# Double-buffered exponent tile in the softmax, with the Vector engine's mask and shift steps moved ahead of the transpose

A Trainium2 kernel in raw Bass, reviewed for correctness before it was run.

## The reference

~~~python
import numpy as np
import jax
import jax.numpy as jnp
def _softmax(x, axis=-1):
    return jax.nn.softmax(x, axis=axis)
def _gelu(x):
    return jax.nn.gelu(x, approximate=True)
def _silu(x):
    return jax.nn.silu(x)
def _sigmoid(x):
    return jax.nn.sigmoid(x)
def _layernorm(x, axis=-1, eps=1e-05):
    m = jnp.mean(x, axis=axis, keepdims=True)
    v = jnp.var(x, axis=axis, keepdims=True)
    return (x - m) / jnp.sqrt(v + eps)
def _scatter_add(tgt, idx, src, axis=0):
    return tgt.at[idx].add(src)
def _segment_sum(src, seg, n):
    return jax.ops.segment_sum(src, seg, n)
kernel_name = 'mk_adj_resnorm_d2_adj_r2_d81ae5'
def setup_inputs(seed: int=0):
    np.random.seed(seed)
    _w = jnp.asarray
    def _rec_inputs():
        import jax
        import jax.numpy as jnp
        _gk = jax.random.key(seed)
        x = -0.000125 + 0.9999 * jax.random.normal(jax.random.fold_in(_gk, 1), (128, 64, 512), jnp.float32)
        _w = (1.0 + jnp.arange(64, dtype=jnp.float32)) ** (-0.5)
        _w = _w / _w.mean()
        _pij = jnp.clip(0.125 * _w[:, None] * _w[None, :], 0.0, 1.0)
        _a = jax.random.uniform(jax.random.fold_in(_gk, 2), (64, 64)) < _pij
        adj = _a.astype(jnp.int32)
        return (x, adj)
    x, adj = _rec_inputs()
    def _L0_gnn_setup():
        import jax, jax.numpy as jnp
        import numpy as np
        B, N, E, H = (64, 256, 512, 16)
        DH = E // H
        key = jax.random.key(seed)
        ks = jax.random.split(key, 5)
        x = jax.random.normal(ks[0], (B, N, E), dtype=jnp.float32)
        Wqkv = jax.random.normal(ks[1], (E, 3 * E), dtype=jnp.float32) * 0.02
        bqkv = jnp.zeros((3 * E,), dtype=jnp.float32)
        Wproj = jax.random.normal(ks[2], (E, E), dtype=jnp.float32) * 0.02
        bproj = jnp.zeros((E,), dtype=jnp.float32)
        adj = jax.random.randint(ks[3], (N, N), 0, 2, dtype=jnp.int32)
        return {'x': x, 'Wqkv': Wqkv, 'bqkv': bqkv, 'Wproj': Wproj, 'bproj': bproj, 'adj': adj}
    _L0_gnn_all = _L0_gnn_setup()
    _L0_gnn_in = {k: v for k, v in _L0_gnn_all.items() if k in ('Wqkv', 'bqkv', 'Wproj', 'bproj')}
    del _L0_gnn_all
    def _L1_gnn_setup():
        import jax, jax.numpy as jnp
        import numpy as np
        B, N, E, H = (64, 256, 512, 16)
        DH = E // H
        key = jax.random.key(seed)
        ks = jax.random.split(key, 5)
        x = jax.random.normal(ks[0], (B, N, E), dtype=jnp.float32)
        Wqkv = jax.random.normal(ks[1], (E, 3 * E), dtype=jnp.float32) * 0.02
        bqkv = jnp.zeros((3 * E,), dtype=jnp.float32)
        Wproj = jax.random.normal(ks[2], (E, E), dtype=jnp.float32) * 0.02
        bproj = jnp.zeros((E,), dtype=jnp.float32)
        adj = jax.random.randint(ks[3], (N, N), 0, 2, dtype=jnp.int32)
        return {'x': x, 'Wqkv': Wqkv, 'bqkv': bqkv, 'Wproj': Wproj, 'bproj': bproj, 'adj': adj}
    _L1_gnn_all = _L1_gnn_setup()
    _L1_gnn_in = {k: v for k, v in _L1_gnn_all.items() if k in ('Wqkv', 'bqkv', 'Wproj', 'bproj')}
    del _L1_gnn_all
    return {'x': x, 'adj': adj, 'L0_gnn_Wqkv': _L0_gnn_in['Wqkv'], 'L0_gnn_bqkv': _L0_gnn_in['bqkv'], 'L0_gnn_Wproj': _L0_gnn_in['Wproj'], 'L0_gnn_bproj': _L0_gnn_in['bproj'], 'L1_gnn_Wqkv': _L1_gnn_in['Wqkv'], 'L1_gnn_bqkv': _L1_gnn_in['bqkv'], 'L1_gnn_Wproj': _L1_gnn_in['Wproj'], 'L1_gnn_bproj': _L1_gnn_in['bproj']}
def reference(x, adj, L0_gnn_Wqkv, L0_gnn_bqkv, L0_gnn_Wproj, L0_gnn_bproj, L1_gnn_Wqkv, L1_gnn_bqkv, L1_gnn_Wproj, L1_gnn_bproj):
    import jax
    import jax.numpy as jnp
    def _L0_gnn_ref(x, Wqkv, bqkv, Wproj, bproj, adj):
        import jax, jax.numpy as jnp
        import numpy as np
        B, N, E, H = (64, 256, 512, 16)
        DH = E // H
        b, n, e = x.shape
        h, dh = (H, e // H)
        qkv = (x @ Wqkv + bqkv).reshape(b, n, 3, h, dh)
        qkv = jnp.transpose(qkv, (2, 0, 3, 1, 4))
        q, k, v = (qkv[0], qkv[1], qkv[2])
        mask = adj + jnp.eye(n, dtype=adj.dtype) > 0
        scale = 1.0 / jnp.sqrt(jnp.asarray(dh, dtype=x.dtype))
        scores = jnp.einsum('bhnd,bhmd->bhnm', q, k) * scale
        scores = jnp.where(mask[None, None], scores, jnp.finfo(scores.dtype).min)
        attn = jax.nn.softmax(scores, axis=-1)
        y = jnp.einsum('bhnm,bhmd->bhnd', attn, v)
        y = jnp.transpose(y, (0, 2, 1, 3)).reshape(b, n, e)
        return y @ Wproj + bproj
    def _L1_gnn_ref(x, Wqkv, bqkv, Wproj, bproj, adj):
        import jax, jax.numpy as jnp
        import numpy as np
        B, N, E, H = (64, 256, 512, 16)
        DH = E // H
        b, n, e = x.shape
        h, dh = (H, e // H)
        qkv = (x @ Wqkv + bqkv).reshape(b, n, 3, h, dh)
        qkv = jnp.transpose(qkv, (2, 0, 3, 1, 4))
        q, k, v = (qkv[0], qkv[1], qkv[2])
        mask = adj + jnp.eye(n, dtype=adj.dtype) > 0
        scale = 1.0 / jnp.sqrt(jnp.asarray(dh, dtype=x.dtype))
        scores = jnp.einsum('bhnd,bhmd->bhnm', q, k) * scale
        scores = jnp.where(mask[None, None], scores, jnp.finfo(scores.dtype).min)
        attn = jax.nn.softmax(scores, axis=-1)
        y = jnp.einsum('bhnm,bhmd->bhnd', attn, v)
        y = jnp.transpose(y, (0, 2, 1, 3)).reshape(b, n, e)
        return y @ Wproj + bproj
    x = _layernorm(x + _L0_gnn_ref(x, L0_gnn_Wqkv, L0_gnn_bqkv, L0_gnn_Wproj, L0_gnn_bproj, adj), axis=-1)
    x = _layernorm(x + _L1_gnn_ref(x, L1_gnn_Wqkv, L1_gnn_bqkv, L1_gnn_Wproj, L1_gnn_bproj, adj), axis=-1)
    return x
_drawn_inputs = setup_inputs
def setup_inputs(seed=0):
    import zlib
    import numpy as np
    out = dict(_drawn_inputs(seed))
    spreads = {'L0_gnn_bqkv': (0.0, 0.1),
     'L0_gnn_bproj': (0.0, 0.1),
     'L1_gnn_bqkv': (0.0, 0.1),
     'L1_gnn_bproj': (0.0, 0.1)}
    factors = {}
    for name, (base, spread) in spreads.items():
        noise = np.random.default_rng([zlib.crc32(name.encode()), seed]).standard_normal(out[name].shape)
        drawn = base * np.exp(spread * noise) if base else spread * noise
        out[name] = jnp.asarray(drawn.astype(out[name].dtype))
    for name, factor in factors.items():
        out[name] = (out[name] * factor).astype(out[name].dtype)
    return out
~~~

## The kernel before

This version passed the check below.

~~~python
import numpy as np
import concourse.bass as bass
from concourse import mybir
from contextlib import ExitStack
FP32 = mybir.dt.float32
FP32R = mybir.dt.float32r
INT32 = mybir.dt.int32
ALU = mybir.AluOpType
ACT = mybir.ActivationFunctionType
AX = mybir.AxisListType
GRAPHS, NODES, E, H = 128, 64, 512, 16
DH = E // H
P = 128
LAYERS = 2
Q = 32
PAIRS = GRAPHS * NODES // P
GROUP = 4
TOK = GROUP * P
KT = E // P
HG = P // DH
HALVES = NODES // Q
SLOTS = LAYERS * PAIRS
AHEAD = 2 * GROUP
LOAD = AHEAD + 2
X_RING = 4
UNROLL = 2 * GROUP
LOOPS = PAIRS // UNROLL - 1
TILES = 2 * KT
QKA = [[2], [4], [6], []]
QKM = [[], [], [7], []]
QKB = [[3], [5], [], [TILES, TILES + 1]]
SCALE = float(DH) ** -0.5
EPS = 1e-5
MASKED = 3.0e38
LOADED = 16
def gnn_kernel(nc, x, adj, ident, eye, weights, out):
    ctx = ExitStack()
    with ctx:
        def sb(name, shape, dt=FP32):
            return ctx.enter_context(nc.sbuf_tensor(name, shape, dt))
        def pb(name, shape):
            return ctx.enter_context(nc.psum_tensor(name, shape, FP32))
        def sem(name):
            return ctx.enter_context(nc.semaphore(name))
        hidden = nc.dram_tensor("hidden", [PAIRS * P, E], FP32, kind="Internal").ap()
        sources = [x, hidden]
        targets = [hidden, out]
        w_stage = sb("w_stage", [P, KT, 2 * E])
        wqk_h = sb("wqk_h", [P, KT, 2 * E], FP32R)
        wqk_l = sb("wqk_l", [P, KT, 2 * E], FP32R)
        wv_h = sb("wv_h", [P, KT, E], FP32R)
        wv_l = sb("wv_l", [P, KT, E], FP32R)
        wp_h = sb("wp_h", [P, KT, E], FP32R)
        wp_l = sb("wp_l", [P, KT, E], FP32R)
        b_qk = sb("b_qk", [P, LAYERS, TILES])
        b_v = sb("b_v", [P, LAYERS, E])
        b_p = sb("b_p", [P, LAYERS, E])
        idn = sb("idn", [P, P])
        adj_i = sb("adj_i", [P, NODES], INT32)
        eye_s = sb("eye_s", [P, NODES])
        mask = sb("mask", [P, NODES])
        minus_half = sb("minus_half", [P, 1])
        x_in = [sb(f"x_in{b}", [P, E]) for b in range(4)]
        xt_h = [sb(f"xt_h{b}", [P, KT, TOK], FP32R) for b in range(2)]
        xt_l = [sb(f"xt_l{b}", [P, KT, TOK], FP32R) for b in range(2)]
        q_t = [sb(f"q_t{b}", [P, KT, TOK]) for b in range(2)]
        k_t = [sb(f"k_t{b}", [P, KT, TOK]) for b in range(2)]
        k_x = sb("k_x", [P, KT, HG, P])
        v_s = [sb(f"v_s{b}", [P, E]) for b in range(2)]
        t_s = sb("t_s", [P, H * NODES])
        e_s = sb("e_s", [P, H * NODES])
        p_t = sb("p_t", [P, H, 2, NODES])
        y_h = sb("y_h", [P, E], FP32R)
        y_l = sb("y_l", [P, E], FP32R)
        x_res = [sb(f"x_res{b}", [P, E]) for b in range(2)]
        z_out = [sb(f"z_out{b}", [P, E]) for b in range(2)]
        red = sb("red", [P, H * HALVES])
        red_x = sb("red_x", [P, H * HALVES])
        row_max = sb("row_max", [P, H])
        row_sum = sb("row_sum", [P, H * HALVES])
        row_inv = sb("row_inv", [P, H * HALVES])
        stats = sb("stats", [P, 6])
        mean_var = sb("mean_var", [P, 2])
        var_eps = sb("var_eps", [P, 1])
        minus_mean = sb("minus_mean", [P, 1])
        rstd = sb("rstd", [P, 1])
        ps_s = pb("ps_s", [P, H * NODES])
        ps_qk = [pb(f"ps_qk{b}", [P, TOK]) for b in range(2)]
        ps_v = pb("ps_v", [P, E])
        ps_t = pb("ps_t", [P, KT * P])
        ps_y = pb("ps_y", [P, E])
        ps_z = pb("ps_z", [P, E])
        first_banks = [ps_t, ps_y, ps_z, ps_v]
        ident_in = sem("ident_in")
        const_in = sem("const_in")
        bias_in = sem("bias_in")
        wk_in = sem("wk_in")
        wq_in = sem("wq_in")
        w_rest_in = sem("w_rest_in")
        x_loaded = [sem(f"x_loaded{b}") for b in range(4)]
        res_loaded = [sem(f"res_loaded{b}") for b in range(2)]
        stored = [sem(f"stored{b}") for b in range(2)]
        zeroed = sem("zeroed")
        mask_step = sem("mask_step")
        w_high = sem("w_high")
        wk_low = sem("wk_low")
        wq_low = sem("wq_low")
        wv_low = sem("wv_low")
        wp_low = sem("wp_low")
        qk_done = sem("qk_done")
        v_done = sem("v_done")
        t_done = sem("t_done")
        s_done = sem("s_done")
        pv_done = sem("pv_done")
        proj_done = sem("proj_done")
        qk_kept = sem("qk_kept")
        xh_kept = sem("xh_kept")
        xt_kept = sem("xt_kept")
        kx_built = sem("kx_built")
        v_kept = sem("v_kept")
        masked = sem("masked")
        dve_step = sem("dve_step")
        shifted = sem("shifted")
        exp_done = sem("exp_done")
        inv_ready = sem("inv_ready")
        normed = sem("normed")
        pt_ready = sem("pt_ready")
        yh_kept = sem("yh_kept")
        yl_kept = sem("yl_kept")
        xb_ready = sem("xb_ready")
        z_ready = sem("z_ready")
        var_ready = sem("var_ready")
        pool_step = sem("pool_step")
        out_ready = sem("out_ready")
        V_CREDIT = YL_CREDIT = Z_CREDIT = 1
        SOFTMAX_STEPS = 4
        POOL_STEPS = 3
        W_HIGHS = 4
        Q_COLS, K_COLS = slice(0, E), slice(E, 2 * E)
        class Slot:
            def __init__(self, layer, j, k):
                self.layer, self.j, self.k = layer, j, k
                self.p = k % GROUP
                self.last = not isinstance(j, int) or layer * PAIRS + UNROLL * j + k
                self.fixed = isinstance(j, int)
            def count(self, plus=0, each=1):
                return self.j * (UNROLL * each) + each * (self.layer * PAIRS + self.k + plus)
            def ring(self, plus, size, more=0):
                c = (self.layer * PAIRS + self.k + plus) // size + 1 + more
                return self.j * (UNROLL // size * LOADED) + LOADED * c
            def tiles(self, t):
                g = (self.layer * PAIRS + self.k) // GROUP + 1
                return self.j * (UNROLL // GROUP * TILES) + TILES * g + t + 1
            def tile_pair(self, t):
                return GROUP * (1 + t // TILES) - self.p
            def has(self, plus):
                return not self.fixed or self.count(plus) < SLOTS
            def pair(self, plus):
                m = self.layer * PAIRS + self.k + plus
                if self.fixed:
                    m += UNROLL * self.j
                    return m // PAIRS, (m % PAIRS) * P
                return self.layer, self.j * (UNROLL * P) + (self.k + plus) * P
        def run_slots(eng, slot, between=None, loops=LOOPS):
            for layer in range(LAYERS):
                with eng.Fori(0, loops) as j:
                    for k in range(UNROLL):
                        slot(Slot(layer, j, k))
                for j in range(loops, PAIRS // UNROLL):
                    for k in range(UNROLL):
                        slot(Slot(layer, j, k))
                if between is not None and layer + 1 < LAYERS:
                    between(layer + 1)
        def wait_qk_split(eng, layer):
            eng.wait_ge(wk_low, layer + 1)
            eng.wait_ge(wq_low, layer + 1)
        block = ctx.enter_context(nc.Block())
        passed = sem("passed")
        CONSTS = 3 * LOADED
        @block.sync
        def _(sp):
            def load_x(layer, row, b):
                sp.dma_start(x_in[b][:], sources[layer][bass.ds(row, P), :]).then_inc(x_loaded[b], LOADED)
            def load_w_k(layer):
                w = weights[layer][0].rearrange("(t p) n -> p t n", p=P)
                sp.dma_start(w_stage[:, :, K_COLS], w[:, :, E:2 * E]).then_inc(wk_in, LOADED)
            def load_w_q(layer):
                w = weights[layer][0].rearrange("(t p) n -> p t n", p=P)
                sp.dma_start(w_stage[:, :, Q_COLS], w[:, :, 0:E]).then_inc(wq_in, LOADED)
            def load_w_rest(layer):
                w = weights[layer][0].rearrange("(t p) n -> p t n", p=P)
                wp = weights[layer][2].rearrange("(t p) n -> p t n", p=P)
                sp.dma_start(w_stage[:, :, 0:E], w[:, :, 2 * E:3 * E]).then_inc(w_rest_in, LOADED)
                sp.dma_start(w_stage[:, :, E:2 * E], wp).then_inc(w_rest_in, LOADED)
            sp.sem_inc(stored[0], LOADED)
            sp.sem_inc(stored[1], LOADED)
            sp.dma_start(idn[:], ident).then_inc(ident_in, LOADED)
            for m in range(4):
                load_x(0, m * P, m)
            load_w_k(0)
            for m in range(4, 8):
                sp.wait_ge(t_done, m - 3)
                load_x(0, m * P, m % 4)
            load_w_q(0)
            sp.dma_start(x_res[0][:], sources[0][0:P, :]).then_inc(res_loaded[0], LOADED)
            for m in range(8, LOAD):
                sp.wait_ge(t_done, m - 3)
                load_x(0, m * P, m % 4)
            wait_qk_split(sp, 0)
            load_w_rest(0)
            def slot(s):
                if s.fixed and s.j == LOOPS and s.layer + 1 < LAYERS and s.k == 0:
                    sp.wait_ge(wv_low, s.layer + 1)
                    sp.wait_ge(wp_low, s.layer + 1)
                    load_w_k(s.layer + 1)
                    load_w_q(s.layer + 1)
                if s.has(LOAD):
                    sp.wait_ge(t_done, s.count(LOAD - 3))
                    sp.sem_inc(passed, 1)
                    layer, row = s.pair(LOAD)
                    if layer > 0:
                        sp.wait_ge(stored[s.k % 2], s.ring(LOAD - PAIRS, 2, 1))
                        sp.sem_inc(passed, 1)
                    load_x(layer, row, (s.k + LOAD) % 4)
                if s.has(1):
                    sp.wait_ge(out_ready, s.count(0) + Z_CREDIT)
                    sp.sem_inc(passed, 1)
                    layer, row = s.pair(1)
                    if layer > 0:
                        sp.wait_ge(stored[(s.k + 1) % 2], s.ring(1 - PAIRS, 2, 1))
                        sp.sem_inc(passed, 1)
                    sp.dma_start(x_res[(s.k + 1) % 2][:], sources[layer][bass.ds(row, P), :]
                                 ).then_inc(res_loaded[(s.k + 1) % 2], LOADED)
                sp.wait_ge(out_ready, s.count(1) + Z_CREDIT)
                sp.sem_inc(passed, 1)
                layer, row = s.pair(0)
                sp.dma_start(targets[layer][bass.ds(row, P), :], z_out[s.k % 2][:]
                             ).then_inc(stored[s.k % 2], LOADED)
                if s.fixed and s.j == LOOPS and s.layer + 1 < LAYERS and s.k == GROUP:
                    wait_qk_split(sp, s.layer + 1)
                    load_w_rest(s.layer + 1)
            run_slots(sp, slot, loops=LOOPS - 1)
            for b in range(2):
                sp.wait_ge(stored[b], LOADED * (SLOTS // 2 + 1))
        @block.tensor
        def _(pe):
            def dense(ps, lhs_h, lhs_l, rhs_h, rhs_l):
                for t in range(KT):
                    nc.tensor.matmul(ps, lhs_l(t), rhs_h(t), start=(t == 0), stop=False)
                    nc.tensor.matmul(ps, lhs_h(t), rhs_l(t), start=False, stop=False)
                    last = nc.tensor.matmul(ps, lhs_h(t), rhs_h(t), start=False, stop=(t == KT - 1))
                return last
            def transpose_x(b, ps=ps_t):
                for t in range(KT):
                    last = nc.tensor.transpose(ps[:, t * P:(t + 1) * P], x_in[b][:, t * P:(t + 1) * P], idn[:])
                last.then_inc(t_done, 1)
            def qk_tile(t, par, count):
                par, t = (par + t // TILES) % 2, t % TILES
                c0 = E + t * P if t < KT else (t - KT) * P
                if isinstance(count, int) and count <= 2:
                    pass
                else:
                    pe.wait_ge(qk_kept, count - 2)
                dense(ps_qk[t % 2][:],
                      lambda r: wqk_h[:, r, c0:c0 + P], lambda r: wqk_l[:, r, c0:c0 + P],
                      lambda r: xt_h[par][:, r, :], lambda r: xt_l[par][:, r, :]).then_inc(qk_done, 1)
            def scores(par, p):
                for g in range(KT):
                    for b in range(2):
                        for nh in range(HALVES):
                            r, n0 = Q * (HALVES * b + nh), p * P + b * NODES + nh * Q
                            last = nc.tensor.matmul(
                                ps_s[r:r + Q, g * HG * NODES:(g + 1) * HG * NODES].rearrange("p (h m) -> p h m", h=HG),
                                q_t[par][:, g, n0:n0 + Q], k_x[:, g, :, b * NODES:(b + 1) * NODES],
                                start=True, stop=True)
                last.then_inc(s_done, 1)
            pe.wait_ge(ident_in, LOADED)
            for m in range(AHEAD):
                pe.wait_ge(x_loaded[m % 4], LOADED * (m // 4 + 1))
                if m >= len(first_banks):
                    pe.wait_ge(xt_kept, m + 1 - len(first_banks))
                transpose_x(m % 4, first_banks[m % len(first_banks)])
            pe.wait_ge(xt_kept, GROUP)
            for t in range(TILES):
                if t == 0:
                    pe.wait_ge(wk_low, 1)
                if t == KT:
                    pe.wait_ge(wq_low, 1)
                qk_tile(t, 0, t + 1)
            pe.wait_ge(qk_kept, TILES)
            pe.wait_ge(kx_built, 1)
            scores(0, 0)
            pe.wait_ge(xt_kept, AHEAD)
            qk_tile(TILES, 0, TILES + 1)
            pe.wait_ge(kx_built, 2)
            pe.wait_ge(masked, 1)
            scores(0, 1)
            qk_tile(TILES + 1, 0, TILES + 2)
            def next_tiles(s, tiles):
                for t in tiles:
                    if s.has(s.tile_pair(t)):
                        if t == TILES:
                            pe.wait_ge(xt_kept, s.count(AHEAD + 1))
                            if s.fixed and s.k < GROUP and s.layer + 1 < LAYERS:
                                pe.wait_ge(wk_low, s.layer + 2)
                        if t == KT and s.fixed and s.k > GROUP and s.layer + 1 < LAYERS:
                            pe.wait_ge(wq_low, s.layer + 2)
                        qk_tile(t, 1 - (s.k // GROUP) % 2, s.tiles(t))
            def next_scores(s):
                if s.has(2):
                    if s.p == GROUP - 2:
                        pe.wait_ge(qk_kept, s.tiles(TILES - 1))
                    pe.wait_ge(kx_built, s.count(3))
                    pe.wait_ge(masked, s.count(2))
                    scores(((s.k + 2) // GROUP) % 2, (s.k + 2) % GROUP)
            def slot(s):
                par = (s.k // GROUP) % 2
                next_tiles(s, QKA[s.p])
                if s.k == 0:
                    pe.wait_ge(wv_low, s.layer + 1)
                pe.wait_ge(v_kept, s.count(0) + V_CREDIT)
                tok = slice(s.p * P, s.p * P + P)
                dense(ps_v[:],
                      lambda r: xt_h[par][:, r, tok], lambda r: xt_l[par][:, r, tok],
                      lambda r: wv_h[:, r, :], lambda r: wv_l[:, r, :]).then_inc(v_done, 1)
                next_tiles(s, QKM[s.p])
                if s.has(AHEAD):
                    pe.wait_ge(x_loaded[s.k % 4], s.ring(AHEAD, 4))
                    pe.wait_ge(xt_kept, s.count(AHEAD))
                    transpose_x(s.k % 4)
                if not QKM[s.p]:
                    next_scores(s)
                pe.wait_ge(v_kept, s.count(1) + V_CREDIT)
                pe.wait_ge(pt_ready, s.count(1))
                pe.wait_ge(yl_kept, s.count(0) + YL_CREDIT)
                for g in range(KT):
                    for hh in range(HG):
                        h = HG * g + hh
                        last = nc.tensor.matmul(ps_y[DH * hh:DH * hh + DH, g * P:(g + 1) * P],
                                                v_s[s.k % 2][:, DH * h:DH * h + DH],
                                                p_t[:, h, :, :].rearrange("p b n -> p (b n)"),
                                                start=True, stop=True)
                last.then_inc(pv_done, 1)
                if QKM[s.p]:
                    next_scores(s)
                next_tiles(s, QKB[s.p])
                if s.k == 0:
                    pe.wait_ge(wp_low, s.layer + 1)
                pe.wait_ge(yl_kept, s.count(1) + YL_CREDIT)
                pe.wait_ge(z_ready, s.count(0) + Z_CREDIT)
                dense(ps_z[:],
                      lambda r: y_h[:, r * P:(r + 1) * P], lambda r: y_l[:, r * P:(r + 1) * P],
                      lambda r: wp_h[:, r, :], lambda r: wp_l[:, r, :]).then_inc(proj_done, 1)
            run_slots(pe, slot)
        @block.scalar
        def _(act):
            def keep_qk(t, par, layer, count):
                par, t = (par + t // TILES) % 2, t % TILES
                act.wait_ge(qk_done, count)
                dst = k_t[par][:, t, :] if t < KT else q_t[par][:, t - KT, :]
                nc.scalar.activation(dst, ps_qk[t % 2][:], ACT.Identity,
                                     bias=b_qk[:, layer, t:t + 1]).then_inc(qk_kept, 1)
            def keep_xh(par, p, ps=ps_t):
                nc.scalar.copy(xt_h[par][:, :, p * P:(p + 1) * P],
                               ps[:].rearrange("p (t c) -> p t c", t=KT)).then_inc(xh_kept, 1)
            def build_kx(par, p):
                for hh in range(HG):
                    rows = slice(DH * hh, DH * hh + DH)
                    last = nc.scalar.copy(k_x[rows, :, hh, :], k_t[par][rows, :, p * P:(p + 1) * P])
                last.then_inc(kx_built, 1)
            def exp():
                t = t_s[:].rearrange("p (h c m) -> p h c m", h=H, c=HALVES)
                e = e_s[:].rearrange("p (h c m) -> p h c m", h=H, c=HALVES)
                for b in range(2):
                    for nh in range(HALVES):
                        for mh in range(HALVES):
                            r_n, r_m = Q * (HALVES * b + nh), Q * (HALVES * b + mh)
                            last = nc.scalar.activation(e[r_m:r_m + Q, :, nh, :], t[r_n:r_n + Q, :, mh, :],
                                                        ACT.Exp, scale=SCALE)
                last.then_inc(exp_done, 1)
            def split_w_k(layer):
                act.wait_ge(wk_in, LOADED * (layer + 1))
                nc.scalar.copy(wqk_h[:, :, K_COLS], w_stage[:, :, K_COLS]).then_inc(w_high, 1)
            def split_w_q(layer):
                act.wait_ge(wq_in, LOADED * (layer + 1))
                nc.scalar.copy(wqk_h[:, :, Q_COLS], w_stage[:, :, Q_COLS]).then_inc(w_high, 1)
            def split_w_v(layer):
                act.wait_ge(w_rest_in, 2 * LOADED * (layer + 1))
                nc.scalar.copy(wv_h[:], w_stage[:, :, 0:E]).then_inc(w_high, 1)
            def split_w_proj(layer):
                if layer:
                    act.wait_ge(proj_done, PAIRS * layer)
                nc.scalar.copy(wp_h[:], w_stage[:, :, E:2 * E]).then_inc(w_high, 1)
            act.dma_start(eye_s[:], eye).then_inc(const_in, LOADED)
            for b in range(2):
                act.dma_start(adj_i[b * NODES:(b + 1) * NODES, :], adj).then_inc(const_in, LOADED)
            with nc.allow_non_contiguous_dma(reason="biases by partition, once"):
                for layer in range(LAYERS):
                    b = weights[layer][1]
                    act.dma_start(b_qk[:, layer, 0:KT], b[E:2 * E].rearrange("(t p) -> p t", p=P)).then_inc(bias_in, LOADED)
                    act.dma_start(b_qk[:, layer, KT:TILES], b[0:E].rearrange("(t p) -> p t", p=P)).then_inc(bias_in, LOADED)
                    act.dma_start(b_v[:, layer, :], b[2 * E:3 * E].unsqueeze(0).to_broadcast([P, E])).then_inc(bias_in, LOADED)
                    act.dma_start(b_p[:, layer, :], weights[layer][3].unsqueeze(0).to_broadcast([P, E])).then_inc(bias_in, LOADED)
            for m in range(AHEAD):
                if m == GROUP:
                    split_w_k(0)
                act.wait_ge(t_done, m + 1)
                keep_xh(m // GROUP, m % GROUP, first_banks[m % len(first_banks)])
            split_w_q(0)
            act.wait_ge(bias_in, 4 * LAYERS * LOADED)
            for t in range(TILES):
                keep_qk(t, 0, 0, t + 1)
                if t == KT:
                    act.wait_ge(qk_kept, KT)
                    act.wait_ge(zeroed, 1)
                    build_kx(0, 0)
            split_w_v(0)
            act.wait_ge(s_done, 1)
            build_kx(0, 1)
            keep_qk(TILES, 0, 0, TILES + 1)
            act.wait_ge(shifted, 1)
            exp()
            act.wait_ge(s_done, 2)
            build_kx(0, 2)
            keep_qk(TILES + 1, 0, 0, TILES + 2)
            split_w_proj(0)
            act.wait_ge(shifted, 2)
            exp()
            def keep_tiles(s, tiles):
                for t in tiles:
                    if s.has(s.tile_pair(t)):
                        keep_qk(t, 1 - (s.k // GROUP) % 2, s.pair(s.tile_pair(t))[0], s.tiles(t))
            def slot(s):
                par = (s.k // GROUP) % 2
                switch = s.fixed and s.j == LOOPS and s.layer + 1 < LAYERS
                keep_tiles(s, QKA[s.p])
                keep_tiles(s, QKM[s.p])
                if switch and s.k == GROUP - 2:
                    act.wait_ge(qk_done, TILES * PAIRS // GROUP * (s.layer + 1))
                    split_w_k(s.layer + 1)
                if s.has(AHEAD):
                    act.wait_ge(t_done, s.count(AHEAD + 1))
                    keep_xh(par, s.p)
                if switch and s.k == UNROLL - 1:
                    act.wait_ge(v_done, PAIRS * (s.layer + 1))
                    split_w_v(s.layer + 1)
                act.wait_ge(pv_done, s.count(1))
                nc.scalar.copy(y_h[:], ps_y[:]).then_inc(yh_kept, 1)
                if s.has(3):
                    act.wait_ge(s_done, s.count(3))
                    if s.p == GROUP - 3:
                        act.wait_ge(qk_kept, s.tiles(KT - 1))
                    build_kx(((s.k + 3) // GROUP) % 2, (s.k + 3) % GROUP)
                if switch and s.k == GROUP - 1:
                    split_w_q(s.layer + 1)
                keep_tiles(s, QKB[s.p])
                if s.has(2):
                    act.wait_ge(shifted, s.count(3))
                    exp()
            run_slots(act, slot, between=split_w_proj)
        @block.vector
        def _(dve):
            def across_halves(steps):
                dve.wait_ge(dve_step, steps + 1)
                for qd in range(4):
                    o = qd ^ 1
                    last = nc.vector.tensor_copy(red_x[Q * qd:Q * qd + Q, :], red[Q * o:Q * o + Q, :])
                last.then_inc(dve_step, 1)
                dve.wait_ge(dve_step, steps + 2)
                nc.vector.tensor_tensor(row_sum[:], red[:], red_x[:], ALU.add).then_inc(dve_step, 1)
                dve.wait_ge(dve_step, steps + 3)
            def add_mask():
                nc.vector.tensor_tensor(t_s[:].rearrange("p (h c) -> p h c", h=H),
                                        ps_s[:].rearrange("p (h c) -> p h c", h=H),
                                        mask[:].unsqueeze(1).to_broadcast([P, H, NODES]),
                                        ALU.add).then_inc(masked, 1)
            def subtract_max(count, steps):
                t = t_s[:].rearrange("p (h c) -> p h c", h=H)
                dve.wait_ge(masked, count)
                nc.vector.reduce_max(row_max[:], t, axis=AX.X).then_inc(dve_step, 1)
                dve.wait_ge(dve_step, steps + 1)
                nc.vector.tensor_tensor(t, t, row_max[:].unsqueeze(2).to_broadcast([P, H, NODES]),
                                        ALU.subtract).then_inc(shifted, 1)
            def invert_sum(steps):
                nc.vector.reduce_sum(red[:], e_s[:].rearrange("p (c m) -> p c m", m=Q), axis=AX.X).then_inc(dve_step, 1)
                across_halves(steps)
                nc.vector.reciprocal(row_inv[:], row_sum[:]).then_inc(inv_ready, 1)
            def transpose_p():
                for b in range(2):
                    rows = slice(NODES * b, NODES * b + NODES)
                    last = nc.vector.transpose(p_t[rows, :, b, :],
                                               e_s[rows, :].rearrange("p (h c) -> p h c", h=H))
                last.then_inc(pt_ready, 1)
            def keep_xl(par, p, ps=ps_t):
                cols = slice(p * P, (p + 1) * P)
                nc.vector.tensor_tensor(xt_l[par][:, :, cols], ps[:].rearrange("p (t c) -> p t c", t=KT),
                                        xt_h[par][:, :, cols].bitcast(FP32), ALU.subtract).then_inc(xt_kept, 1)
            def low_part(low, stage, high):
                return nc.vector.tensor_tensor(low, stage, high.bitcast(FP32), ALU.subtract)
            def split_k_low(layer):
                dve.wait_ge(w_high, W_HIGHS * layer + 1)
                low_part(wqk_l[:, :, K_COLS], w_stage[:, :, K_COLS], wqk_h[:, :, K_COLS]).then_inc(wk_low, 1)
            dve.sem_inc(v_kept, V_CREDIT)
            dve.sem_inc(yl_kept, YL_CREDIT)
            dve.sem_inc(z_ready, Z_CREDIT)
            nc.vector.memset(k_x[:], 0.0).then_inc(zeroed, 1)
            nc.vector.memset(minus_half[:], -0.5).then_inc(mask_step, 1)
            for b in range(2):
                nc.vector.memset(p_t[NODES * b:NODES * b + NODES, :, 1 - b, :], 0.0).then_inc(mask_step, 1)
            for m in range(AHEAD):
                if m == GROUP:
                    split_k_low(0)
                dve.wait_ge(xh_kept, m + 1)
                keep_xl(m // GROUP, m % GROUP, first_banks[m % len(first_banks)])
            dve.wait_ge(const_in, CONSTS)
            nc.vector.tensor_tensor(mask[:], adj_i[:], eye_s[:], ALU.add).then_inc(mask_step, 1)
            dve.wait_ge(mask_step, 4)
            nc.vector.tensor_scalar(mask[:], mask[:], 0.0, -1.0, ALU.is_gt, ALU.add).then_inc(mask_step, 1)
            dve.wait_ge(mask_step, 5)
            nc.vector.tensor_scalar(mask[:], mask[:], MASKED, None, ALU.mult).then_inc(mask_step, 1)
            dve.wait_ge(mask_step, 6)
            dve.wait_ge(s_done, 1)
            add_mask()
            subtract_max(1, 0)
            dve.wait_ge(bias_in, 4 * LAYERS * LOADED)
            dve.wait_ge(exp_done, 1)
            invert_sum(1)
            dve.wait_ge(s_done, 2)
            add_mask()
            dve.wait_ge(normed, 1)
            transpose_p()
            subtract_max(2, SOFTMAX_STEPS)
            dve.wait_ge(w_high, W_HIGHS)
            low_part(wp_l[:], w_stage[:, :, E:2 * E], wp_h[:]).then_inc(wp_low, 1)
            def slot(s):
                par = (s.k // GROUP) % 2
                b = s.k % 2
                steps = s.count(1, SOFTMAX_STEPS) + 1
                dve.wait_ge(v_done, s.count(1))
                nc.vector.tensor_tensor(v_s[b][:], ps_v[:], b_v[:, s.layer, :], ALU.add).then_inc(v_kept, 1)
                if s.has(AHEAD):
                    dve.wait_ge(xh_kept, s.count(AHEAD + 1))
                    keep_xl(par, s.p)
                if s.has(1):
                    dve.wait_ge(exp_done, s.count(2))
                    invert_sum(steps)
                dve.wait_ge(yh_kept, s.count(1))
                nc.vector.tensor_tensor(y_l[:], ps_y[:], y_h[:].bitcast(FP32), ALU.subtract).then_inc(yl_kept, 1)
                if s.has(1):
                    dve.wait_ge(normed, s.count(2))
                    dve.wait_ge(pv_done, s.count(1))
                    transpose_p()
                if s.has(2):
                    dve.wait_ge(s_done, s.count(3))
                    add_mask()
                    subtract_max(s.count(3), steps + 3)
                dve.wait_ge(proj_done, s.count(1))
                dve.wait_ge(xb_ready, s.count(1))
                nc.vector.tensor_tensor(x_res[b][:], ps_z[:], x_res[b][:], ALU.add).then_inc(z_ready, 1)
                dve.wait_ge(z_ready, s.count(1) + Z_CREDIT)
                nc.vector.bn_stats(stats[:], x_res[b][:]).then_inc(var_ready, 1)
                dve.wait_ge(var_ready, s.count(0, 2) + 1)
                dve.sem_inc(passed, 1)
                nc.vector.bn_aggr(mean_var[:], stats[:]).then_inc(var_ready, 1)
                if s.fixed and s.k == GROUP - 2 and s.layer + 1 < LAYERS:
                    split_k_low(s.layer + 1)
            run_slots(dve, slot)
        @block.gpsimd
        def _(pool):
            def normalise():
                e = e_s[:].rearrange("p (c m) -> p c m", m=Q)
                nc.gpsimd.tensor_tensor(e, e, row_inv[:].unsqueeze(2).to_broadcast([P, H * HALVES, Q]),
                                        ALU.mult).then_inc(normed, 1)
            def low_part(low, stage, high):
                return nc.gpsimd.tensor_tensor(low, stage, high.bitcast(FP32), ALU.subtract)
            def split_q_low(layer):
                pool.wait_ge(w_high, W_HIGHS * layer + 2)
                low_part(wqk_l[:, :, Q_COLS], w_stage[:, :, Q_COLS], wqk_h[:, :, Q_COLS]).then_inc(wq_low, 1)
            def split_v_low(layer):
                pool.wait_ge(w_high, W_HIGHS * layer + 3)
                low_part(wv_l[:], w_stage[:, :, 0:E], wv_h[:]).then_inc(wv_low, 1)
            pool.sem_inc(out_ready, Z_CREDIT)
            split_q_low(0)
            pool.wait_ge(bias_in, 4 * LAYERS * LOADED)
            pool.wait_ge(mask_step, 1)
            split_v_low(0)
            pool.wait_ge(inv_ready, 1)
            normalise()
            def slot(s):
                b = s.k % 2
                pool.wait_ge(res_loaded[b], s.ring(0, 2))
                nc.gpsimd.tensor_tensor(x_res[b][:], x_res[b][:], b_p[:, s.layer, :], ALU.add).then_inc(xb_ready, 1)
                if s.fixed and s.k == GROUP - 1 and s.layer + 1 < LAYERS:
                    split_q_low(s.layer + 1)
                if s.fixed and s.k == UNROLL - 1 and s.layer + 1 < LAYERS:
                    split_v_low(s.layer + 1)
                if s.has(1):
                    pool.wait_ge(inv_ready, s.count(2))
                    normalise()
                pool.wait_ge(var_ready, s.count(1, 2))
                pool.sem_inc(passed, 1)
                nc.gpsimd.tensor_scalar(var_eps[:], mean_var[:, 1:2], EPS, None, ALU.add).then_inc(pool_step, 1)
                nc.gpsimd.tensor_scalar(minus_mean[:], mean_var[:, 0:1], -1.0, None, ALU.mult).then_inc(pool_step, 1)
                pool.wait_ge(pool_step, s.count(0, POOL_STEPS) + 2)
                nc.gpsimd.tensor_tensor(rstd[:], var_eps[:], minus_half[:], ALU.pow).then_inc(pool_step, 1)
                pool.wait_ge(pool_step, s.count(0, POOL_STEPS) + 3)
                pool.wait_ge(stored[b], s.ring(-2, 2, 1))
                pool.sem_inc(passed, 1)
                nc.gpsimd.tensor_scalar(z_out[b][:], x_res[b][:], minus_mean[:], rstd[:],
                                        ALU.add, ALU.mult).then_inc(out_ready, 1)
                if s.fixed and s.k == UNROLL - 1 and s.layer + 1 < LAYERS:
                    pool.wait_ge(w_high, W_HIGHS * (s.layer + 2))
                    low_part(wp_l[:], w_stage[:, :, E:2 * E], wp_h[:]).then_inc(wp_low, 1)
            run_slots(pool, slot)
def kernel(x, adj, L0_gnn_Wqkv, L0_gnn_bqkv, L0_gnn_Wproj, L0_gnn_bproj,
           L1_gnn_Wqkv, L1_gnn_bqkv, L1_gnn_Wproj, L1_gnn_bproj):
    import concourse.bacc as bacc
    from concourse.bass_utils import run_bass_kernel_spmd
    nc = bacc.Bacc("TRN2", target_bir_lowering=False, num_devices=1)
    arrays = {}
    def give(name, a):
        a = np.ascontiguousarray(a)
        arrays[name] = a
        return nc.dram_tensor(name, a.shape, mybir.dt.from_np(a.dtype), kind="ExternalInput").ap()
    args = [
        give("x", np.asarray(x).reshape(GRAPHS * NODES, E)),
        give("adj", np.asarray(adj)),
        give("ident", np.eye(P, dtype=np.float32)),
        give("eye", np.tile(np.eye(NODES, dtype=np.float32), (P // NODES, 1))),
        [[give("wqkv0", L0_gnn_Wqkv), give("bqkv0", L0_gnn_bqkv), give("wproj0", L0_gnn_Wproj), give("bproj0", L0_gnn_bproj)],
         [give("wqkv1", L1_gnn_Wqkv), give("bqkv1", L1_gnn_bqkv), give("wproj1", L1_gnn_Wproj), give("bproj1", L1_gnn_bproj)]],
    ]
    out = nc.dram_tensor("out", [GRAPHS * NODES, E], FP32, kind="ExternalOutput").ap()
    gnn_kernel(nc, *args, out)
    result = run_bass_kernel_spmd(nc, [arrays], core_ids=[0])
    return result.results[0]["out"].reshape(GRAPHS, NODES, E)
~~~

## The change

The change takes the softmax of the next pair off the critical path. `e_s` becomes two buffers chosen by the parity of the pair, so the Scalar engine can write exponentials for pair k+2 while pair k+1 is still being normalised and transposed. The Vector engine therefore runs `add_mask` and `subtract_max` for pair k+2 before `transpose_p` for pair k+1. This releases `shifted`, and with it `exp`, sooner in both the prologue and the steady slot.

~~~diff
--- before.py
+++ after.py
@@ -67,9 +67,9 @@
         k_t = [sb(f"k_t{b}", [P, KT, TOK]) for b in range(2)]
         k_x = sb("k_x", [P, KT, HG, P])
         v_s = [sb(f"v_s{b}", [P, E]) for b in range(2)]
         t_s = sb("t_s", [P, H * NODES])
-        e_s = sb("e_s", [P, H * NODES])
+        e_s = [sb(f"e_s{b}", [P, H * NODES]) for b in range(2)]
         p_t = sb("p_t", [P, H, 2, NODES])
         y_h = sb("y_h", [P, E], FP32R)
         y_l = sb("y_l", [P, E], FP32R)
         x_res = [sb(f"x_res{b}", [P, E]) for b in range(2)]
@@ -367,15 +367,15 @@
                 for hh in range(HG):
                     rows = slice(DH * hh, DH * hh + DH)
                     last = nc.scalar.copy(k_x[rows, :, hh, :], k_t[par][rows, :, p * P:(p + 1) * P])
                 last.then_inc(kx_built, 1)
-            def exp():
+            def exp(b):
                 t = t_s[:].rearrange("p (h c m) -> p h c m", h=H, c=HALVES)
-                e = e_s[:].rearrange("p (h c m) -> p h c m", h=H, c=HALVES)
-                for b in range(2):
+                e = e_s[b][:].rearrange("p (h c m) -> p h c m", h=H, c=HALVES)
+                for g in range(2):
                     for nh in range(HALVES):
                         for mh in range(HALVES):
-                            r_n, r_m = Q * (HALVES * b + nh), Q * (HALVES * b + mh)
+                            r_n, r_m = Q * (HALVES * g + nh), Q * (HALVES * g + mh)
                             last = nc.scalar.activation(e[r_m:r_m + Q, :, nh, :], t[r_n:r_n + Q, :, mh, :],
                                                         ACT.Exp, scale=SCALE)
                 last.then_inc(exp_done, 1)
             def split_w_k(layer):
@@ -418,15 +418,15 @@
             act.wait_ge(s_done, 1)
             build_kx(0, 1)
             keep_qk(TILES, 0, 0, TILES + 1)
             act.wait_ge(shifted, 1)
-            exp()
+            exp(0)
             act.wait_ge(s_done, 2)
             build_kx(0, 2)
             keep_qk(TILES + 1, 0, 0, TILES + 2)
             split_w_proj(0)
             act.wait_ge(shifted, 2)
-            exp()
+            exp(1)
             def keep_tiles(s, tiles):
                 for t in tiles:
                     if s.has(s.tile_pair(t)):
                         keep_qk(t, 1 - (s.k // GROUP) % 2, s.pair(s.tile_pair(t))[0], s.tiles(t))
@@ -455,9 +455,9 @@
                     split_w_q(s.layer + 1)
                 keep_tiles(s, QKB[s.p])
                 if s.has(2):
                     act.wait_ge(shifted, s.count(3))
-                    exp()
+                    exp(s.k % 2)
             run_slots(act, slot, between=split_w_proj)
         @block.vector
         def _(dve):
             def across_halves(steps):
@@ -480,17 +480,17 @@
                 nc.vector.reduce_max(row_max[:], t, axis=AX.X).then_inc(dve_step, 1)
                 dve.wait_ge(dve_step, steps + 1)
                 nc.vector.tensor_tensor(t, t, row_max[:].unsqueeze(2).to_broadcast([P, H, NODES]),
                                         ALU.subtract).then_inc(shifted, 1)
-            def invert_sum(steps):
-                nc.vector.reduce_sum(red[:], e_s[:].rearrange("p (c m) -> p c m", m=Q), axis=AX.X).then_inc(dve_step, 1)
+            def invert_sum(b, steps):
+                nc.vector.reduce_sum(red[:], e_s[b][:].rearrange("p (c m) -> p c m", m=Q), axis=AX.X).then_inc(dve_step, 1)
                 across_halves(steps)
                 nc.vector.reciprocal(row_inv[:], row_sum[:]).then_inc(inv_ready, 1)
-            def transpose_p():
-                for b in range(2):
-                    rows = slice(NODES * b, NODES * b + NODES)
-                    last = nc.vector.transpose(p_t[rows, :, b, :],
-                                               e_s[rows, :].rearrange("p (h c) -> p h c", h=H))
+            def transpose_p(b):
+                for g in range(2):
+                    rows = slice(NODES * g, NODES * g + NODES)
+                    last = nc.vector.transpose(p_t[rows, :, g, :],
+                                               e_s[b][rows, :].rearrange("p (h c) -> p h c", h=H))
                 last.then_inc(pt_ready, 1)
             def keep_xl(par, p, ps=ps_t):
                 cols = slice(p * P, (p + 1) * P)
                 nc.vector.tensor_tensor(xt_l[par][:, :, cols], ps[:].rearrange("p (t c) -> p t c", t=KT),
@@ -523,14 +523,14 @@
             add_mask()
             subtract_max(1, 0)
             dve.wait_ge(bias_in, 4 * LAYERS * LOADED)
             dve.wait_ge(exp_done, 1)
-            invert_sum(1)
+            invert_sum(0, 1)
             dve.wait_ge(s_done, 2)
             add_mask()
+            subtract_max(2, SOFTMAX_STEPS)
             dve.wait_ge(normed, 1)
-            transpose_p()
-            subtract_max(2, SOFTMAX_STEPS)
+            transpose_p(0)
             dve.wait_ge(w_high, W_HIGHS)
             low_part(wp_l[:], w_stage[:, :, E:2 * E], wp_h[:]).then_inc(wp_low, 1)
             def slot(s):
                 par = (s.k // GROUP) % 2
@@ -542,19 +542,19 @@
                     dve.wait_ge(xh_kept, s.count(AHEAD + 1))
                     keep_xl(par, s.p)
                 if s.has(1):
                     dve.wait_ge(exp_done, s.count(2))
-                    invert_sum(steps)
+                    invert_sum(1 - b, steps)
                 dve.wait_ge(yh_kept, s.count(1))
                 nc.vector.tensor_tensor(y_l[:], ps_y[:], y_h[:].bitcast(FP32), ALU.subtract).then_inc(yl_kept, 1)
-                if s.has(1):
-                    dve.wait_ge(normed, s.count(2))
-                    dve.wait_ge(pv_done, s.count(1))
-                    transpose_p()
                 if s.has(2):
                     dve.wait_ge(s_done, s.count(3))
                     add_mask()
                     subtract_max(s.count(3), steps + 3)
+                if s.has(1):
+                    dve.wait_ge(normed, s.count(2))
+                    dve.wait_ge(pv_done, s.count(1))
+                    transpose_p(1 - b)
                 dve.wait_ge(proj_done, s.count(1))
                 dve.wait_ge(xb_ready, s.count(1))
                 nc.vector.tensor_tensor(x_res[b][:], ps_z[:], x_res[b][:], ALU.add).then_inc(z_ready, 1)
                 dve.wait_ge(z_ready, s.count(1) + Z_CREDIT)
@@ -566,10 +566,10 @@
                     split_k_low(s.layer + 1)
             run_slots(dve, slot)
         @block.gpsimd
         def _(pool):
-            def normalise():
-                e = e_s[:].rearrange("p (c m) -> p c m", m=Q)
+            def normalise(b):
+                e = e_s[b][:].rearrange("p (c m) -> p c m", m=Q)
                 nc.gpsimd.tensor_tensor(e, e, row_inv[:].unsqueeze(2).to_broadcast([P, H * HALVES, Q]),
                                         ALU.mult).then_inc(normed, 1)
             def low_part(low, stage, high):
                 return nc.gpsimd.tensor_tensor(low, stage, high.bitcast(FP32), ALU.subtract)
@@ -584,9 +584,9 @@
             pool.wait_ge(bias_in, 4 * LAYERS * LOADED)
             pool.wait_ge(mask_step, 1)
             split_v_low(0)
             pool.wait_ge(inv_ready, 1)
-            normalise()
+            normalise(0)
             def slot(s):
                 b = s.k % 2
                 pool.wait_ge(res_loaded[b], s.ring(0, 2))
                 nc.gpsimd.tensor_tensor(x_res[b][:], x_res[b][:], b_p[:, s.layer, :], ALU.add).then_inc(xb_ready, 1)
@@ -595,9 +595,9 @@
                 if s.fixed and s.k == UNROLL - 1 and s.layer + 1 < LAYERS:
                     split_v_low(s.layer + 1)
                 if s.has(1):
                     pool.wait_ge(inv_ready, s.count(2))
-                    normalise()
+                    normalise(1 - b)
                 pool.wait_ge(var_ready, s.count(1, 2))
                 pool.sem_inc(passed, 1)
                 nc.gpsimd.tensor_scalar(var_eps[:], mean_var[:, 1:2], EPS, None, ALU.add).then_inc(pool_step, 1)
                 nc.gpsimd.tensor_scalar(minus_mean[:], mean_var[:, 0:1], -1.0, None, ALU.mult).then_inc(pool_step, 1)
~~~

## The check

The check is the build for the chip, then a run in the instruction-level simulator with its race detector on. The run must end, and the outputs must be finite and agree with the reference within bounds. The ways it can end:

A. it passes
B. a data race: two accesses to the same memory (SBUF, PSUM or DRAM) that nothing orders, a PSUM bank conflict among them
C. a semaphore race: a wait that different increments can meet, or an increment or clear that is not ordered with a wait and can change what the wait sees
D. deadlock or hang: instructions wait on each other for ever, whether the build finds the cycle, the simulator stops, or the run times out
E. NaN or inf turns up in an output or on the way
F. wrong values: finite, but they differ from the reference by more than the check allows
G. a read of memory that was never written or still holds another tile's data, or an access out of bounds
H. the build refuses the kernel: no space, an operand or instruction that the hardware rules do not allow, or a check of the builder such as low-precision accumulation
I. the chip stops the program with an error

## The review, before the run

The removed ordering comes first. Previously `transpose_p` preceded `subtract_max`, so `shifted` also told ACT that the single `e_s` was free. Now ACT may start `exp` for pair k+2 while pair k+1 is still being normalised or transposed, so only the buffer parity protects it.

**Parity of e_s.**
- In slot k, `exp(s.k % 2)` writes pair k+2, which has parity k.
- `invert_sum(1 - b, steps)`, `normalise(1 - b)` and `transpose_p(1 - b)` handle pair k+1.
- The prologue uses `exp(0)`, `exp(1)`, `invert_sum(0, 1)`, `normalise(0)` and `transpose_p(0)`.
- The pair index is 64·layer + 8·j + k, so its parity is that of k in every trip and both layers. No caller keeps the old signature.

**Reuse of one e_s buffer.** Pair k+2 overwrites pair k.
- Pair k was last read by `transpose_p` in DVE slot k-1, or in the prologue for k = 0. That transpose followed `dve.wait_ge(normed, ...)`, so pool's in-place write is covered.
- `act.wait_ge(shifted, s.count(3))` needs an increment from DVE slot k, which is later in program order.
- There is a second, explicit chain. ACT waits `pv_done` ≥ k+1 earlier in slot k, and that PV waited `pt_ready` ≥ k+1, which is the transpose of pair k.

**t_s, still single.** `add_mask` for pair k+2 overwrites what `exp` of pair k+1 reads. DVE has already passed `dve.wait_ge(exp_done, s.count(2))` in the same slot, and has(2) implies has(1). In the prologue, `exp_done` ≥ 1 precedes the second `add_mask`. Safe.

**row_inv and p_t, single.**
- The next reciprocal is in slot k+1, after slot k's wait on `normed` ≥ k+2.
- `transpose_p` still waits `pv_done` ≥ k+1 before rewriting `p_t`.

**ps_s.** `scores` waits `masked` ≥ k+2 and `add_mask` waits `s_done` ≥ k+3, both unchanged. The PSUM tensors fill eight whole banks, so moving `add_mask` creates no new sharing.

**Counts on dve_step.** `transpose_p` never increments it.
- Prologue: reduce_max gives 1, invert_sum gives 2, 3, 4, and the second reduce_max gives 5 against `SOFTMAX_STEPS + 1` = 5.
- Slot 0: steps = 5, invert_sum gives 6, 7, 8, and reduce_max gives 9 against `steps + 3 + 1` = 9. Slot 1 starts at 9.

**Deadlock.** DVE slot k now waits `s_done` ≥ k+3 before producing `pt_ready` = k+2.
- PE issues those scores in slot k, before PV(k), or just after it when p = 2. They need `masked` ≥ k+2 and `kx_built` ≥ k+3, both from slot k-1.
- For p = 2, PV(k) needs only `pt_ready` ≥ k+1, from DVE slot k-1. It also needs `v_kept` ≥ k+2, which DVE supplies at the top of slot k. The p = 2 scores also need tile 7, which ACT keeps at the top of its slot.
- PE first needs `pt_ready` = k+2 in slot k+1, so no cycle closes.
- At the layer switch, pool delays normalise behind `split_q_low` (k = 3) and `split_v_low` (k = 7). These wait on ACT steps that need `s_done` or `v_done` from that slot, not the delayed transpose.
- In the prologue, `split_w_proj(0)` precedes ACT's wait on `shifted` ≥ 2, so DVE's wait on `w_high` is met.
- In the last slots, has(2) fails first and slot 126 still transposes pair 127.

**Space.** This deserves the least trust. Per partition:
- weights and staging 80 KiB, V and projection biases 8, `x_in` 8, `xt` 32, q and k 32;
- `k_x` 8, `v_s` 4, `t_s` 4, `e_s` 8, `p_t` 8, y 4, `x_res` 4, `z_out` 4.

These total 204 KiB, and small tensors add about 2 KiB. The Trainium skill's SBUF page gives about 208 KiB usable after the descriptor scratch. About 2 KiB remain, enough for modest alignment padding.

**Uninitialised data and numerics.** The eight `exp` blocks fill every quadrant and both halves of either buffer before any read. The arithmetic is unchanged: the shift by the row maximum stays ahead of exp.

Chances: A 88%, B 4%, C 1%, D 2%, E 0.5%, F 1%, G 0.5%, H 3%, I 0%.
Forecast: A

## The result

The version passed the check.

## Why

The pass shows that this version builds, ends, raises no race and agrees with the reference. The reasons below come from the code; no slip named here was run.

**Reuse of an `e_s` half.** The old order put `transpose_p` before `subtract_max`, so `shifted` also meant that the one `e_s` had been read. The new order drops that meaning: `exp` of pair k+2 may run while pair k+1 is still being normalised or transposed. Parity keeps the two apart. Slot k writes with `exp(s.k % 2)`, while `invert_sum(1 - b, steps)`, `normalise(1 - b)` and `transpose_p(1 - b)` use the other half. `UNROLL` is 8 and `PAIRS` is 64, both even, so the parity of k is the parity of the pair in every trip and layer.

The half that `exp` overwrites held pair k, and waits on semaphores order each step:
- The reduction precedes the normalisation through `dve_step` and `inv_ready`.
- The normalisation precedes the transpose through `normed`.
- The transpose raises `pt_ready`. PE waits `pe.wait_ge(pt_ready, s.count(1))` before PV(k) and then raises `pv_done`.
- ACT passes `act.wait_ge(pv_done, s.count(1))` earlier in slot k than `exp(s.k % 2)`.

With the new order and a single `e_s`, this chain would clear pair k only, and `exp` could overwrite pair k+1 in use. One index left at `b` in place of `1 - b` would read the wrong pair or race with `exp`.

**`t_s`, still single.** `add_mask` for pair k+2 overwrites what `exp` of pair k+1 reads. `dve.wait_ge(exp_done, s.count(2))` stands earlier in the same DVE slot. In the prologue `dve.wait_ge(exp_done, 1)` precedes the second `add_mask`. Moving `add_mask` above that wait would have taken this explicit order away.

**`row_inv` and `p_t`, still single.** The next reciprocal is in slot k+1, after slot k has waited `normed` ≥ k+2. `transpose_p` kept its wait on `pv_done`, so PV(k) has read `p_t` before it is rewritten.

**Counts.** `transpose_p` does not raise `dve_step`, so the swap leaves its values alone. They run 1, then 2 to 4, then 5 in the prologue, and 6 to 8, then 9 in slot 0. These match the literal offsets in `subtract_max(2, SOFTMAX_STEPS)` and `subtract_max(s.count(3), steps + 3)`. Swapping `subtract_max` with `invert_sum` instead would have shifted them, since its `reduce_max` raises `dve_step`.

**No cycle.** In DVE slot k the wait on `s_done` ≥ k+3 now stands before the transpose that raises `pt_ready` to k+2. On PE, the scores that raise `s_done` to k+3 are issued in slot k, while the first wait for `pt_ready` ≥ k+2 is PV(k+1), one slot later. Those scores need `masked` ≥ k+2 and `kx_built` ≥ k+3, both supplied in slot k-1 (for slot 0, in the prologue). At p = 2 the scores also need tile 7, which ACT keeps at the top of slot k, and they follow PV(k). Its `pt_ready` wait is for k+1, its `yl_kept` wait is met in slot k-1, and its `v_kept` wait is met at the top of DVE slot k. Had PE placed these scores behind a wait on `pt_ready` ≥ k+2, DVE and PE would have waited on each other.

**Space.** The second buffer adds 4 KiB per partition, for about 206 KiB in all. The build accepted it.

Not settled: the exact space left, and whether the reorder gains time. No timing is shown.

## On a chip

No chip run or timing is shown, so both the gain from the earlier `exp` and the result on hardware stay open. The Trainium skill's ScalarE page measures `exp` up to 165 ULP off on trn2 for inputs in [1,2), and nothing shown says whether the simulator reproduces that error.

## The review in hindsight

The forecast was right. The deciding step was to see which guarantee the swap removed ("`shifted` also told ACT that the single `e_s` was free") and then to find another that covers the reused half: "ACT waits `pv_done` ≥ k+1 earlier in slot k, and that PV waited `pt_ready` ≥ k+1". The deadlock paragraph also did needed work, by placing the scores in PE slot k against a first need of `pt_ready` = k+2 in slot k+1.

The first argument for reuse rests on `shifted` being raised "later in program order" than the transpose on the same engine. Nothing shown makes that wrong: the kernel before had no other order between the transpose of pair k+1 and `exp` of pair k+2, and it passed. The second chain names a wait for each hand-over between engines, which is easier to check, and it could have come first. `red` and `row_max`, also single and reused, were not named; the waits on `dve_step`, `normed` and `exp_done` cover them.

"Space" was called the place of least trust. The sum was careful and the build agreed, but the subtler risk lay in the ordering that the swap removed.

## What to carry to other kernels

When two steps on one engine are swapped, ask what a later semaphore used to imply about the earlier step, and find the explicit chain of waits that now carries that meaning. When only one buffer in a pipeline is doubled, check each buffer left single (here `t_s`, `row_inv` and `p_t` among others) against the new order. Recount literal semaphore offsets, and check that the wait moved forward is met by work that does not need the step moved back.
